# Two group-normalized residual convolutions, 3x3 then 5x5, on image batches

A Trainium2 kernel in raw Bass, and a series of changes to it. Each change is traced through the code, then its result is given.

The kernel walks `HALVES` image halves, and the 5x5 convolution of a half runs `LAG` = 3 steps behind its 3x3 convolution. The sync queue loads halves into `x_bands` (6 slots) and `x_own` (2 slots) and moves 3x3 results from `mid` into `mid_bands`, while the vector, scalar and gpsimd queues normalize, split pixels and weights into high and low parts, and add residuals. The tensor queue accumulates high-high, low-high and high-low products in PSUM banks 0 to 3 for the 3x3 and 4 to 7 for the 5x5. All order between queues comes from semaphores: a transfer adds 16, a compute instruction that signals adds 1, and slots are refilled behind counts such as `mid_made`.

## The inputs

The reference program's inputs, by name, type and shape:

~~~text
x: float32 [16, 32, 128, 128]
L0_conv_weight: float32 [32, 32, 3, 3]
L0_conv_threshold: float32 [1]
L1_conv_kernel: float32 [32, 32, 5, 5]
L1_conv_bias: float32 [32]
~~~

## The kernel

This version passes the check below. Parts that the changes do not touch are left out, as marked.

~~~python
from contextlib import ExitStack
import concourse.bass as bass
import concourse.mybir as mybir
F32 = mybir.dt.float32
F16 = mybir.dt.float16
U32 = mybir.dt.uint32
ALU = mybir.AluOpType
ACT = mybir.ActivationFunctionType
AX = mybir.AxisListType
C = 32
Q = 4
P = Q * C
K3, K5 = 3, 5
GROUP = 2
EPS = 1e-5
BANKS = 4
LAG = 3
ALONE = 8
MEMBERS = Q * GROUP
T3, T5 = K3 * K3, K5 * K5
X3_BANK, X5_BANK = 0, 4
X_SLOTS, MID_SLOTS = 2, 5
XB_SLOTS, MB_SLOTS = 6, 3
SPARE = 4
PIECES = 2
PIX = 2.0 ** 7
WTOP = 2.0 ** 14
def two_blocks(nc, x, w3_dram, thr_dram, w5_dram, bias_dram, mix_dram, out):
    N, _, H, W = x.shape
    HALVES = 2 * N
    STEPS = HALVES + LAG
    PITCH = W + 4
    A = H // (2 * Q * Q)
    R3, R5 = A * Q + K3 - 1, A * Q + K5 - 1
    with ExitStack() as ctx:
        def sbuf(name, shape, dt=F32):
            return ctx.enter_context(nc.sbuf_tensor(name, shape, dt))
        def sem(name):
            return ctx.enter_context(nc.semaphore(name))
        mv_dram = nc.dram_tensor("mv_scratch", (N, P, 2, 2), F32, kind="Internal").ap()
        x_bands = sbuf("x_bands", [P, XB_SLOTS, R3, W])
        mid_bands = sbuf("mid_bands", [P, MB_SLOTS, R5, W])
        x_own = sbuf("x_own", [P, X_SLOTS, BANKS, A * W])
# ... lines 44 to 90 left out
        psum = ctx.enter_context(nc.psum_tensor("psum", [P, 8, A * W], F32))
# ... lines 92 to 101 left out
        zeroed = sem("zeroed")
        w5_split = sem("w5_split")
        x_bands_in = [sem(f"x_bands_in{n}") for n in range(XB_SLOTS)]
        mid_bands_in = [sem(f"mid_bands_in{n}") for n in range(MB_SLOTS)]
        x_own_in = [sem(f"x_own_in{n}") for n in range(X_SLOTS)]
        out_stored = [sem(f"out_stored{n}") for n in range(MID_SLOTS)]
        x3_hi_go = sem("x3_hi_go")
        x3_lo_go = sem("x3_lo_go")
        bank3_go = sem("bank3_go")
        x5_hi_go = sem("x5_hi_go")
        x5_lo_go = sem("x5_lo_go")
        w3_go = sem("w3_go")
        apart_go = sem("apart_go")
        code_touched = sem("code_touched")
        c3_whole = sem("c3_whole")
        a5_whole = sem("a5_whole")
        high3_whole = sem("high3_whole")
        b5_whole = sem("b5_whole")
        members_mixed = sem("members_mixed")
        mv_ready = sem("mv_ready")
        mv_out = sem("mv_out")
        mv_in = sem("mv_in")
        mix_loaded = sem("mix_loaded")
# ... lines 125 to 147 left out
        def has3(s):
            return 0 <= s < HALVES
        def has5(s):
            return LAG <= s < HALVES + LAG
        def exchanged(s):
            if s == 2:
                return [("x", 2)]
            if not (LAG <= s < HALVES and s % 2):
                return []
            return [("mid", s // 2)] + ([("x", (s + 3) // 2)] if (s + 3) // 2 < N else [])
        EXCHANGES = [s for s in range(HALVES) if exchanged(s)]
        def exchange_number(s):
            return EXCHANGES.index(s) + 1
        LATE = HALVES - LAG - 1
        HALF_BANKS = BANKS // 2
        LAST = HALVES - 1
        LAST_GROUPS = (slice(HALF_BANKS, BANKS), slice(0, HALF_BANKS))
        def added_before(k, b):
            return BANKS * min(k, LATE) + HALF_BANKS * max(k - LATE, 0) + b
        def column(kind):
            return slice(0, 1) if kind == "x" else slice(1, 2)
        ROOTS = [("x", 0), ("x", 1), ("mid", 0)] + [stat for t in range(HALVES) for stat in exchanged(t)]
        MOVES = Q * Q + 2
        ON_SCALAR = range(1, LAG + 1)
        CLEARED = 4 + XB_SLOTS + 2 * MB_SLOTS
        def quad(q):
            return slice(q * C, (q + 1) * C)
        def own_rows(image, r, j):
            return image.rearrange("c (r i m j) w -> r j c (i m) w", r=2, i=BANKS, j=Q)[r, j]
        def as_rows(t, j, slot, banks=slice(0, BANKS)):
            return t[quad(j), slot, banks, :].rearrange("p i (m w) -> p (i m) w", w=W)
        def band(r, i, halo):
            first = A * Q * (BANKS * r + i) - halo
            return max(first, 0), min(first + A * Q + 2 * halo, H), max(-first, 0)
        def pad_rows(r, halo):
            return (0, slice(0, halo)) if r == 0 else (Q - 1, slice(A * Q + halo, A * Q + 2 * halo))
        def piece(h, i, j):
            first = A * i - (1 if j >= 2 and i else 0)
            last = A * (i + 1) + (1 if j < 2 and i + 1 < BANKS else 0)
            top = 2 + j + A * (first - A * i)
            return (mid_bands[quad(i), h % MB_SLOTS, top:top + A * (last - first - 1) + 1:A, :],
                    as_rows(mid, j, h % MID_SLOTS)[:, first:last, :])
        block = ctx.enter_context(nc.Block())
        @block.sync
        def _(sp):
            def load_own(h, behind=None, count=0):
                for j in range(Q):
                    if behind is not None and j == 1:
                        sp.wait_ge(behind, 16 * count)
                    sp.dma_start(as_rows(x_own, j, h % X_SLOTS), own_rows(x[h // 2], h % 2, j),
                                 ).then_inc(x_own_in[h % X_SLOTS], 16)
            def store_out(k, banks, quads=range(Q)):
                for j in quads:
                    sp.dma_start(own_rows(out[k // 2], k % 2, j)[:, A * banks.start:A * banks.stop, :],
                                 as_rows(mid, j, k % MID_SLOTS, banks)).then_inc(out_stored[k % MID_SLOTS], 16)
            def load_bands(h, behind=None, count=0):
                for i in range(Q):
                    if behind is not None and i == 1:
                        sp.wait_ge(behind, 16 * count)
                    y0, y1, at = band(h % 2, i, 1)
                    sp.dma_start(x_bands[quad(i), h % XB_SLOTS, at:at + y1 - y0, :], x[h // 2][:, y0:y1, :],
                                 ).then_inc(x_bands_in[h % XB_SLOTS], 16)
            def move_mid(h):
                sp.wait_ge(mid_made, PIECES * (h + 1))
                for i in range(Q):
                    for j in range(Q):
                        to, rows = piece(h, i, j)
                        sp.dma_start(to, rows).then_inc(mid_bands_in[h % MB_SLOTS], 16)
            def move_edges(n, source, to):
                sp.wait_ge(mid_made, PIECES * (2 * n + source + 1))
                for e in range(2):
                    if source < to:
                        sp.dma_start(mid_bands[quad(0), (2 * n + 1) % MB_SLOTS, e, :],
                                     mid[quad(2 + e), 2 * n % MID_SLOTS, BANKS - 1, (A - 1) * W:A * W],
                                     ).then_inc(mid_bands_in[(2 * n + 1) % MB_SLOTS], 16)
                    else:
                        sp.dma_start(mid_bands[quad(Q - 1), 2 * n % MB_SLOTS, 2 + A * Q + e, :],
                                     mid[quad(e), (2 * n + 1) % MID_SLOTS, 0, 0:W],
                                     ).then_inc(mid_bands_in[2 * n % MB_SLOTS], 16)
            for q in range(Q // 2):
                sp.dma_start(w3[quad(q), :, :], w3_dram.rearrange("i a b o -> i (a b) o")).then_inc(w3_loaded, 16)
            load_bands(0)
            load_bands(1, x_bands_in[0], Q)
            for q in range(Q):
                sp.dma_start(w5[quad(q), :, :], w5_dram.rearrange("i a b o -> i (a b) o")).then_inc(w_loaded, 16)
            load_bands(2, x_bands_in[1], Q)
            load_bands(3, x_bands_in[2], Q)
            load_own(0, x_bands_in[3], Q)
            load_own(1, x_own_in[0], Q)
            sp.wait_ge(mid_made, PIECES)
            load_own(2, x_own_in[1], Q)
            move_mid(0)
            move_edges(0, 1, 0)
            load_bands(4, mid_bands_in[0], MOVES)
            load_own(3, x_bands_in[4], Q)
            move_edges(0, 0, 1)
            load_bands(5, x_own_in[1], 2 * Q)
            move_mid(2)
            load_bands(6, mid_bands_in[2], Q * Q)
            load_bands(7, x_bands_in[0], 2 * Q)
            sp.wait_ge(a5_whole, 1)
            load_own(LAG + 1)
            move_edges(1, 1, 0)
            move_edges(1, 0, 1)
            move_mid(LAG)
            load_own(LAG + 2)
            load_bands(8)
            for s in range(LAG + 1, STEPS + 1):
                if has5(s - 1):
                    k = s - 1 - LAG
                    if k < LATE:
                        sp.wait_ge(out_added, BANKS * (k + 1))
                        store_out(k, slice(0, BANKS))
                    elif k == LAST:
                        for g, banks in enumerate(LAST_GROUPS):
                            sp.wait_ge(last_out, g + 1)
                            store_out(k, banks, range(Q // 2))
                    else:
                        sp.wait_ge(late_added, k - LATE + 1)
                        store_out(k, slice(HALF_BANKS, BANKS))
                        sp.wait_ge(out_added, added_before(k, HALF_BANKS))
                        store_out(k, slice(0, HALF_BANKS))
                if has3(s + XB_SLOTS - 1):
                    sp.wait_ge(norm1, s + 1)
                    load_bands(s + XB_SLOTS - 1)
                if has3(s):
# ... lines 274 to 279 left out
            for n in range(MID_SLOTS):
                sp.wait_ge(out_stored[n], 16 * Q * sum(1 if k < LATE else 2 for k in range(n, HALVES, MID_SLOTS)))
        @block.gpsimd
        def _(pool):
            for t in (x3_hi, x3_lo, x5_hi, x5_lo):
                nc.gpsimd.memset(t[:, :, 0:2], 0.0)
                nc.gpsimd.memset(t[:, :, PITCH - 2:PITCH], 0.0).then_inc(zeroed, 1)
            cleared = 4
            for n in range(XB_SLOTS):
                pool.wait_ge(zeroed, cleared)
                q, at = pad_rows(n % 2, 1)
                nc.gpsimd.memset(x_bands[quad(q), n, at, :], 0.0).then_inc(zeroed, 1)
                cleared += 1
            for n in range(MB_SLOTS):
                for r in range(2):
                    pool.wait_ge(zeroed, cleared)
                    q, at = pad_rows(r, 2)
                    nc.gpsimd.memset(mid_bands[quad(q), n, at, :], 0.0).then_inc(zeroed, 1)
                    cleared += 1
            pool.wait_ge(zeroed, CLEARED)
            pool.wait_ge(w5_bounded, 1)
            nc.gpsimd.tensor_scalar(w5[:, :, :], w5[:, :, :], wfac[:, 1:2], None, ALU.mult).then_inc(w5_scaled, 1)
            pool.wait_ge(w5_hi_made, 1)
            nc.gpsimd.tensor_tensor(s5_lo[:, :, :], w5[:, :, :], s5_hi[:, :, :], ALU.subtract).then_inc(w5_split, 1)
            pool.wait_ge(mid_made, PIECES * 2)
            for i in range(Q):
                for j in range(Q):
                    to, rows = piece(1, i, j)
                    pool.dma_start(to, rows).then_inc(mid1_moved, 16)
            def add_out(k, b):
                pool.wait_ge(conv5_out, added_before(k, b + 1))
                m = mid[:, k % MID_SLOTS, b, :]
                nc.gpsimd.tensor_tensor(m, m, conv_out[:, b, :], ALU.add).then_inc(out_added, 1)
            for k in range(LAST):
                for b in range(BANKS if k < LATE else HALF_BANKS):
                    add_out(k, b)
                if k == LATE + 1:
                    pool.wait_ge(bias_loaded, 16 * Q)
                    pool.wait_ge(norm2, HALVES)
                    m = mid[:, LAST % MID_SLOTS, :, :]
                    nc.gpsimd.tensor_scalar(m, m, bias[:, 0:1], None, ALU.add).then_inc(bias_added, 1)
        @block.scalar
        def _(act):
            def take_root(stat):
                act.wait_ge(var_ready, ROOTS.index(stat) + 1)
                at = column(stat[0])
                nc.scalar.activation(root[:, at], gvar[:, at], ACT.Sqrt).then_inc(root_ready, 1)
            def high3(h):
                act.wait_ge(norm1, h + 1)
                if h:
                    act.wait_ge(high3_whole, h)
                nc.scalar.activation(x3_hi[:, :, 2:2 + W], x_bands[:, h % XB_SLOTS, :, :], ACT.Copy).then_inc(hi3_done, 1)
                act.drain().then_inc(x3_hi_go, 1)
            def high3_first():
                act.wait_ge(scale_known, 1)
                act.wait_ge(zeroed, CLEARED)
                nc.scalar.activation(x3_hi[:, :, 2:2 + W], x_bands[:, 0, :, :], ACT.Identity,
                                     bias=nbias[:, 0:1], scale=gscale[:, 0:1]).then_inc(act_scaled, 1)
                act.wait_ge(act_scaled, 1)
                q, at = pad_rows(0, 1)
                nc.scalar.activation(x3_hi[quad(q), at, 2:2 + W], zeros[quad(q), 0:W].rearrange("p (a w) -> p a w", w=W),
                                     ACT.Copy).then_inc(hi3_done, 1)
                act.drain().then_inc(x3_hi_go, 1)
            def high5_first():
                nonlocal by_scalar
                by_scalar += 1
                act.wait_ge(scale_known, 3)
                act.wait_ge(mid_bands_in[0], 16 * MOVES)
                nc.scalar.activation(x5_hi[:, :, 2:2 + W], mid_bands[:, 0, :, :], ACT.Identity,
                                     bias=nbias[:, 1:2], scale=gscale[:, 1:2]).then_inc(act_scaled, 1)
                act.wait_ge(act_scaled, by_scalar)
                q, at = pad_rows(0, 2)
                nc.scalar.activation(x5_hi[quad(q), at, 2:2 + W], zeros[quad(q), :].rearrange("p (a w) -> p a w", w=W),
                                     ACT.Copy).then_inc(hi5_done, 1)
            def high_w5():
                act.wait_ge(w5_scaled, 1)
                nc.scalar.activation(s5_hi[:, :, :], w5[:, :, :], ACT.Copy).then_inc(w5_hi_made, 1)
            def high5(k):
                act.wait_ge(norm2, k + 1)
                if k:
                    act.wait_ge(a5_whole, k)
                nc.scalar.activation(x5_hi[:, :, 2:2 + W], mid_bands[:, k % MB_SLOTS, :, :], ACT.Copy).then_inc(hi5_done, 1)
            def scale_by(which, v):
                nonlocal by_scalar
                by_scalar += 1
                at = slice(which, which + 1)
                nc.scalar.activation(v, v, ACT.Identity, bias=nbias[:, at], scale=gscale[:, at]).then_inc(act_scaled, 1)
                act.wait_ge(act_scaled, by_scalar)
            def normalize3(h):
                act.wait_ge(scale_known, 1 if h < 2 else 2)
                act.wait_ge(x_bands_in[h % XB_SLOTS], 16 * Q * (h // XB_SLOTS + 1))
                act.wait_ge(bn_x, BANKS * (h + 1))
                scale_by(0, x_bands[:, h % XB_SLOTS, :, :])
                q, at = pad_rows(h % 2, 1)
                nc.scalar.activation(x_bands[quad(q), h % XB_SLOTS, at, :],
                                     zeros[quad(q), 0:W].rearrange("p (a w) -> p a w", w=W), ACT.Copy).then_inc(norm1, 1)
            def normalize5(k):
                n = k % MB_SLOTS
                act.wait_ge(scale_known, 3 + k // 2)
                act.wait_ge(mid_bands_in[n], 16 * (MOVES * (k // MB_SLOTS + 1) - (Q * Q if n == 1 else 0)))
                if k == 1:
                    act.wait_ge(mid1_moved, 16 * Q * Q)
                scale_by(1, mid_bands[:, n, :, :])
                q, at = pad_rows(k % 2, 2)
                nc.scalar.activation(mid_bands[quad(q), n, at, :],
                                     zeros[quad(q), :].rearrange("p (a w) -> p a w", w=W), ACT.Copy).then_inc(norm2, 1)
            def take_conv5(k, b):
                if k == 0 and b == 0:
                    act.wait_ge(bias_loaded, 16 * Q)
                act.wait_ge(b5_whole, k + 1)
                if k:
                    act.wait_ge(out_added, added_before(k - 1, b + 1))
                nc.scalar.activation(conv_out[:, b, :], psum[:, X5_BANK + b, :], ACT.Identity,
                                     bias=bias[:, 0:1], scale=unscale[:, 1:2]).then_inc(conv5_out, 1)
            def spread_stats(s):
                e = exchange_number(s)
                act.wait_ge(mv_ready, e)
                act.dma_start(mv_dram[e - 1], mv[:, :, :]).then_inc(mv_out, 16)
            def gather_stats(s):
                e = exchange_number(s)
                act.wait_ge(mv_out, 16 * e)
                act.dma_start(every_mv[:, :, :, :].rearrange("p q k v -> p (q k v)"),
                              mv_dram[e - 1:e].rearrange("a q k v -> a (q k v)").to_broadcast([P, 4 * P]),
                              ).then_inc(mv_in, 16)
# ... lines 404 to 415 left out
            for s in range(STEPS + 1):
# ... lines 417 to 423 left out
                if s == LAG:
                    act.wait_ge(w5_split, 1)
                if has5(s):
                    act.drain().then_inc(x5_hi_go, 1)
                if s == LAG:
                    spread_stats(s - 1)
# ... lines 430 to 460 left out
        def _(dve):
# ... lines 462 to 467 left out
            def own_step(ins):
                steps_w[0] += 1
                ins.then_inc(wchain, 1)
                dve.wait_ge(wchain, steps_w[0])
            def stat_step(ins):
                steps_g[0] += 1
                ins.then_inc(gstep, 1)
                dve.wait_ge(gstep, steps_g[0])
            def over_partitions(to, src):
                n = src.shape[1]
                own_step(nc.vector.tensor_copy(across[:, 0:n, :], src.unsqueeze(2).to_broadcast([P, n, C])))
                own_step(nc.vector.transpose(turned[:, 0:n, :].rearrange("p n c -> p (n c)"),
                                             across[:, 0:n, :].rearrange("p n c -> p (n c)")))
                own_step(nc.vector.tensor_reduce(to, turned[:, 0:n, :], AX.X, ALU.add))
            def largest(w, n):
                own_step(nc.vector.tensor_reduce(bound[:, n:n + 1], w[:, :, :].rearrange("p t o -> p (t o)"), AX.X,
                                                 ALU.max, apply_absolute_value=True))
            def power_of_two(n):
                at = slice(n, n + 1)
                own_step(nc.vector.tensor_scalar(power[:, at], total[:, at], 2.0 ** -100, None, ALU.max))
                own_step(nc.vector.tensor_scalar(power[:, at].bitcast(U32), power[:, at].bitcast(U32), 0x7F800000, None,
                                                 ALU.bitwise_and))
                own_step(nc.vector.reciprocal(wfac[:, at], power[:, at]))
                own_step(nc.vector.tensor_scalar(wfac[:, at], wfac[:, at], WTOP, None, ALU.mult))
            def undo_power(n):
                at = slice(n, n + 1)
                nc.vector.tensor_scalar(unscale[:, at], power[:, at], 1.0 / (WTOP * PIX), None, ALU.mult)
            def split_w3():
                own_step(nc.vector.tensor_scalar(w3n[:, :, :], w3n[:, :, :], wfac[:, 0:1], None, ALU.mult))
                own_step(nc.vector.tensor_copy(s3_hi[:, :, :], w3n[:, :, :]))
                nc.vector.tensor_tensor(s3_lo[:, :, :], w3n[:, :, :], s3_hi[:, :, :], ALU.subtract).then_inc(w3_go, 1)
            def setup3():
                dve.wait_ge(w3_loaded, 16 * Q)
# ... lines 501 to 516 left out
                undo_power(0)
            def stats_in(h, banks):
                dve.wait_ge(x_bands_in[h % XB_SLOTS], 16 * Q * (h // XB_SLOTS + 1))
                for b in banks:
                    rows = x_bands[:, h % XB_SLOTS, 1 + A * b:1 + A * (b + 1), :]
                    nc.vector.bn_stats(bn_in[:, h // 2 % 2, h % 2, b, :], rows.rearrange("p a w -> p (a w)")).then_inc(bn_x, 1)
            def aggregate(kind, n, told=None):
                if kind == "x":
                    dve.wait_ge(bn_x, BANKS * 2 * (n + 1))
                    src = bn_in[:, n % 2, :, :, :]
                else:
                    dve.wait_ge(bn_mid, BANKS * 2 * (n + 1))
                    src = bn_out[:, :, :, :]
                ins = nc.vector.bn_aggr(mv[:, 0 if kind == "x" else 1, :], src.rearrange("p r b k -> p (r b k)"))
                if told is not None:
                    ins.then_inc(told, 1)
            def set_apart(kind, n):
                at = 0 if kind == "x" else 1
                dve.wait_ge(bn_x if kind == "x" else bn_mid, BANKS * 2 * (n + 1))
                src = bn_in[:, n % 2, :, :, :] if kind == "x" else bn_out[:, :, :, :]
                stat_step(nc.vector.bn_aggr(mv[:, at, :], src.rearrange("p r b k -> p (r b k)")))
                dve.wait_ge(mix_loaded, 16)
                for v in range(2):
                    nc.vector.tensor_scalar(apart[:, v, :], which, mv[:, at, v:v + 1], None, ALU.mult).then_inc(apart_go, 1)
            def combine(stat):
                at = column(stat[0])
                dve.wait_ge(members_mixed, ROOTS.index(stat) + 1)
                stat_step(nc.vector.tensor_copy(members[:, :, :].rearrange("p v r -> p (v r)"), psum[:, X5_BANK, 0:2 * MEMBERS]))
                nc.vector.scalar_tensor_tensor(product[:, 0, 0:MEMBERS], members[:, 1, :], 1.0, ones[:, 0:MEMBERS],
                                               ALU.mult, ALU.mult, accum_out=sums[:, 0, at])
                stat_step(nc.vector.scalar_tensor_tensor(product[:, 1, 0:MEMBERS], members[:, 0, :], 1.0, ones[:, 0:MEMBERS],
                                                         ALU.mult, ALU.mult, accum_out=gmean[:, at]))
                stat_step(nc.vector.tensor_scalar(deviation[:, 0:MEMBERS], members[:, 0, :], float(MEMBERS), gmean[:, at],
                                                  ALU.mult, ALU.subtract))
                stat_step(nc.vector.scalar_tensor_tensor(product[:, 0, 0:MEMBERS], deviation[:, 0:MEMBERS], 1.0 / MEMBERS,
                                                         deviation[:, 0:MEMBERS], ALU.mult, ALU.mult,
                                                         accum_out=sums[:, 1, at]))
                nc.vector.scalar_tensor_tensor(gvar[:, at], sums[:, 0, at], EPS, sums[:, 1, at],
                                               ALU.add, ALU.add).then_inc(var_ready, 1)
# ... lines 556 to 568 left out
            def scale_of(stat):
                at = column(stat[0])
                dve.wait_ge(root_ready, ROOTS.index(stat) + 1)
                stat_step(nc.vector.reciprocal(rinv[:, at], root[:, at]))
                stat_step(nc.vector.tensor_tensor(newton[:, at], gvar[:, at], rinv[:, at], ALU.mult))
                stat_step(nc.vector.tensor_tensor(newton[:, at], newton[:, at], rinv[:, at], ALU.mult))
                stat_step(nc.vector.tensor_scalar(newton[:, at], newton[:, at], -0.5, 1.5, ALU.mult, ALU.add))
                stat_step(nc.vector.scalar_tensor_tensor(gscale[:, at], rinv[:, at], PIX, newton[:, at],
                                                         ALU.mult, ALU.mult))
                if stat[0] == "mid" or stat[1] < 2:
                    nc.vector.scalar_tensor_tensor(nbias[:, at], gmean[:, at], -1.0, gscale[:, at],
                                                   ALU.mult, ALU.mult).then_inc(scale_known, 1)
            def normalize3(h):
                dve.wait_ge(x_bands_in[h % XB_SLOTS], 16 * Q * (h // XB_SLOTS + 1))
                v = x_bands[:, h % XB_SLOTS if h else SPARE, :, :]
                nc.vector.tensor_scalar(v, x_bands[:, h % XB_SLOTS, :, :], gmean[:, 0:1], gscale[:, 0:1], ALU.subtract, ALU.mult).then_inc(scaled, 1)
                dve.wait_ge(scaled, h + 1 - (len(ON_SCALAR) if h else 0))
                q, at = pad_rows(h % 2, 1)
                pad = x_bands[quad(q), h % XB_SLOTS if h else SPARE, at, :]
                if h:
                    nc.vector.memset(pad, 0.0).then_inc(norm1, 1)
                else:
                    nc.vector.memset(pad, 0.0).then_inc(first_cleared, 1)
                    dve.wait_ge(first_cleared, 1)
                    nc.vector.drain().then_inc(norm1, 1)
            def normalize5_first():
                dve.wait_ge(mid_bands_in[0], 16 * MOVES)
                dve.wait_ge(hi5_done, 1)
                v = mid_bands[:, 0, :, :]
                nc.vector.tensor_scalar(v, v, gmean[:, 1:2], gscale[:, 1:2], ALU.subtract, ALU.mult).then_inc(mid_scaled, 1)
                dve.wait_ge(mid_scaled, 1)
                q, at = pad_rows(0, 2)
                nc.vector.memset(mid_bands[quad(q), 0, at, :], 0.0).then_inc(first_cleared, 1)
                dve.wait_ge(first_cleared, 2)
                nc.vector.drain().then_inc(norm2, 1)
            def low3(h):
                dve.wait_ge(hi3_done, h + 1)
                if h:
                    dve.wait_ge(c3_whole, h)
                nc.vector.tensor_tensor(x3_lo[:, :, 2:2 + W], x_bands[:, h % XB_SLOTS if h else SPARE, :, :], x3_hi[:, :, 2:2 + W],
                                        ALU.subtract).then_inc(x3_lo_go, 1)
            def low5(k):
                dve.wait_ge(hi5_done, k + 1)
                if k:
                    dve.wait_ge(b5_whole, k)
                nc.vector.tensor_tensor(x5_lo[:, :, 2:2 + W], mid_bands[:, k % MB_SLOTS, :, :], x5_hi[:, :, 2:2 + W],
                                        ALU.subtract).then_inc(x5_lo_go, 1)
            def take_conv3(h):
                if h >= MID_SLOTS:
                    dve.wait_ge(out_stored[h % MID_SLOTS], 16 * Q * (h // MID_SLOTS))
                dve.wait_ge(x_own_in[h % X_SLOTS], 16 * Q * (h // X_SLOTS + 1))
                dve.wait_ge(c3_whole, h + 1)
                each = BANKS // PIECES
                for p in range(PIECES):
                    at = slice(each * p, each * (p + 1))
                    nc.vector.scalar_tensor_tensor(mid[:, h % MID_SLOTS, at, :],
                                                   psum[:, X3_BANK + at.start:X3_BANK + at.stop, :], unscale[:, 0:1],
                                                   x_own[:, h % X_SLOTS, at, :], ALU.mult, ALU.add).then_inc(mid_made, 1)
                dve.drain().then_inc(bank3_go, 1)
            def stats_out(h):
                for b in range(BANKS):
                    dve.wait_ge(mid_made, PIECES * h + b * PIECES // BANKS + 1)
                    nc.vector.bn_stats(bn_out[:, h % 2, b, :], mid[:, h % MID_SLOTS, b, :]).then_inc(bn_mid, 1)
            def take_late(k):
                dve.wait_ge(b5_whole, k + 1)
                if k == LATE:
                    dve.wait_ge(bias_loaded, 16 * Q)
                    dve.wait_ge(out_added, BANKS * LATE)
                else:
                    dve.wait_ge(late_added, k - LATE)
                at = slice(HALF_BANKS, BANKS)
                nc.vector.tensor_scalar(conv_out[:, at, :], psum[:, X5_BANK + at.start:X5_BANK + at.stop, :],
                                        unscale[:, 1:2], bias[:, 0:1], ALU.mult, ALU.add).then_inc(late_out, 1)
            def add_late(k):
                dve.wait_ge(late_out, k - LATE + 1)
                m = mid[:, k % MID_SLOTS, HALF_BANKS:BANKS, :]
                nc.vector.tensor_tensor(m, m, conv_out[:, HALF_BANKS:BANKS, :], ALU.add).then_inc(late_added, 1)
            setup3()
            stats_in(0, range(BANKS))
            stats_in(1, range(BANKS))
            set_apart("x", 0)
            dve.wait_ge(w_loaded, 16 * Q)
            largest(w5, 1)
            dve.drain().then_inc(bank3_go, 1)
            combine(("x", 0))
            scale_of(("x", 0))
            dve.wait_ge(zeroed, CLEARED)
            normalize3(0)
            over_partitions(total[:, 1:2], bound[:, 1:2])
            power_of_two(1)
            undo_power(1)
            low3(0)
            nc.vector.drain().then_inc(w5_bounded, 1)
            stats_in(2, range(BANKS))
            stats_in(3, range(BANKS))
            set_apart("x", 1)
            take_conv3(0)
            low3(1)
            combine(("x", 1))
            scale_of(("x", 1))
            stats_out(0)
            take_conv3(1)
            low3(2)
            stats_out(1)
            set_apart("mid", 0)
            take_conv3(2)
# ... lines 675 to 694 left out
            for s in range(LAG + 1, STEPS):
# ... lines 696 to 716 left out
                if exchanged(s):
                    aggregate("mid", s // 2, None if len(exchanged(s)) > 1 else mv_ready)
                    if len(exchanged(s)) > 1:
                        aggregate("x", (s + 3) // 2, mv_ready)
                if has3(s + 1):
                    low3(s + 1)
            dve.wait_ge(b5_whole, LAST + 1)
            dve.wait_ge(bias_added, 1)
            for at in LAST_GROUPS:
                m = mid[:, LAST % MID_SLOTS, at, :]
                nc.vector.scalar_tensor_tensor(m, psum[:, X5_BANK + at.start:X5_BANK + at.stop, :], unscale[:, 1:2], m,
                                               ALU.mult, ALU.add).then_inc(last_out, 1)
        @block.tensor
        def _(pe):
            def columns(k, part=slice(None)):
                for dx in sorted(range(k), key=lambda d: abs(d - k // 2))[part]:
                    x0 = 2 - k // 2 + dx
                    yield dx, x0, max(0, 2 - x0), min(W, W + 2 - x0)
            def pairs(w, src, k, bank, start=False, every=None, part=slice(None)):
                for dx, x0, c0, c1 in columns(k, part):
                    for dy in range(1, k):
                        at = dx * k + k - 1 - dy
                        for i in range(Q):
                            for J in range(2):
                                top = 2 * J + dy
                                ins = nc.tensor.matmul(
                                    psum[2 * C * J:2 * C * (J + 1), bank + i, :].rearrange("p (a w) -> p a w", a=A)[:, :, c0:c1],
                                    w[quad(i), at:at + 2, :].rearrange("p t o -> p (t o)"),
                                    src[quad(i), top:top + A * (A - 1) + 1:A, x0 + c0:x0 + c1],
                                    start=start and dx == k // 2 and dy == 1, stop=True, skip_group_check=True,
                                    tile_position=(i * C, 2 * C * J))
                    if dx == 1 and every is not None:
                        pe.nop().then_inc(every, -1)
                return ins
            def singles(w, src, k, bank):
                for dx, x0, c0, c1 in columns(k):
                    for i in range(Q):
                        for j in range(Q):
                            dy = 0 if j % 2 == 0 else k - 1
                            at = dx * k + k - 1 - dy
                            ins = nc.tensor.matmul(
                                psum[quad(j), bank + i, :].rearrange("p (a w) -> p a w", a=A)[:, :, c0:c1], w[quad(i), at, :],
                                src[quad(i), j + dy:j + dy + A * (A - 1) + 1:A, x0 + c0:x0 + c1],
                                start=False, stop=True, skip_group_check=True, tile_position=(i * C, j * C))
                return ins
            def pairs3_high():
                pe.wait_ge(bank3_go, 1)
                pe.wait_ge(x3_hi_go, 1)
                pairs(s3_hi, x3_hi, K3, X3_BANK, start=True, every=x3_hi_go)
                pairs(s3_lo, x3_hi, K3, X3_BANK, every=bank3_go)
            def pairs3_low():
                pe.wait_ge(x3_lo_go, 1)
                pairs(s3_hi, x3_lo, K3, X3_BANK, every=x3_lo_go)
            def singles3():
                singles(s3_hi, x3_hi, K3, X3_BANK)
                singles(s3_lo, x3_hi, K3, X3_BANK).then_inc(high3_whole, 1)
                singles(s3_hi, x3_lo, K3, X3_BANK).then_inc(c3_whole, 1)
            def singles5():
                pe.wait_ge(x5_lo_go, 1)
                singles(s5_hi, x5_lo, K5, X5_BANK)
                singles(s5_hi, x5_hi, K5, X5_BANK)
                singles(s5_lo, x5_hi, K5, X5_BANK).then_inc(a5_whole, 1)
            def pairs5_low():
                pairs(s5_hi, x5_lo, K5, X5_BANK, every=x5_lo_go).then_inc(b5_whole, 1)
            def mix_members(stat):
                pe.wait_ge(apart_go, 2 * (ROOTS.index(stat) + 1))
                nc.tensor.matmul(psum[:, X5_BANK, 0:2 * MEMBERS], mix, apart[:, :, :].rearrange("p v r -> p (v r)"),
                                 start=True, stop=True).then_inc(members_mixed, 1)
            def keep_warm(n):
                for _ in range(n):
                    nc.tensor.matmul(psum[:, X5_BANK + 3, :], warm[:, 0:P], warm[:, :], start=True, stop=True)
            only = [pe.engine]
            step = pe.alloc_register("step")
            pe.reg_mov(step, 0)
            pe.br("fetch_second")
            with nc.body("lead_conv", valid_engines=only):
                pairs3_high()
                pairs3_low()
                singles3()
                pe.reg_add(step, step, 1)
                pe.br_eq(step, 1, on_true="lead_x1", on_false="lead_later")
            with nc.body("lead_x1", valid_engines=only):
                mix_members(("x", 1))
                keep_warm(4)
                pe.br("lead_conv")
            with nc.body("lead_later", valid_engines=only):
                pe.br_lt(step, LAG, on_true="lead_warm", on_false="lead_mid")
            with nc.body("lead_warm", valid_engines=only):
                keep_warm(8)
                pe.br("lead_conv")
            with nc.body("lead_start", valid_engines=only):
                pe.wait_ge(warm_set, 1)
                pe.wait_ge(mix_loaded, 16)
                mix_members(("x", 0))
                keep_warm(14)
                pe.wait_ge(w3_go, 1)
                pe.br("lead_conv")
            with nc.body("lead_mid", valid_engines=only):
                mix_members(("mid", 0))
                keep_warm(4)
                pe.br("lead_end")
            with nc.body("lead_end", valid_engines=only):
                pe.addr_align(256, offset=0, max_nops=0)
                pe.br("whole_step")
            with nc.body("whole_step", valid_engines=only):
                hint = pe.mark_branch_hint_location()
                pairs3_high()
                pairs3_low()
                pe.br("conv5")
            with nc.body("fetch_second", valid_engines=only):
                pe.nop().then_inc(code_touched, 1)
                pe.br("fetch_third")
            with nc.body("conv5", valid_engines=only):
                pe.wait_ge(x5_hi_go, 1)
                pairs(s5_hi, x5_hi, K5, X5_BANK, start=True, every=x5_hi_go)
                pe.br("conv5_more")
            with nc.body("fetch_third", valid_engines=only):
                pe.nop().then_inc(code_touched, 1)
                pe.br("fetch_fourth")
            with nc.body("conv5_more", valid_engines=only):
                pairs(s5_lo, x5_hi, K5, X5_BANK, part=slice(0, 3))
                pe.br("conv5_last")
            with nc.body("fetch_fourth", valid_engines=only):
                pe.nop().then_inc(code_touched, 1)
                pe.br("lead_start")
            with nc.body("conv5_last", valid_engines=only):
                pairs(s5_lo, x5_hi, K5, X5_BANK, part=slice(3, K5))
                pe.br_lt(step, HALVES, on_true="conv3_rest", on_false="conv5_rest")
            with nc.body("conv3_rest", valid_engines=only):
                singles3()
            with nc.body("conv5_rest", valid_engines=only):
                singles5()
                pe.reg_add(step, step, 1)
                pairs5_low()
                pe.br_lt(step, HALVES, on_true="whole_step", on_false="last_steps").branch_hint(hint)
            with nc.body("last_steps", valid_engines=only):
                pe.br_lt(step, STEPS, on_true="conv5", on_false="all_done")
            nc.switch_bb("all_done")
_INS = ["x", "L0_conv_weight", "L0_conv_threshold", "L1_conv_kernel", "L1_conv_bias"]
def kernel(**inputs):
# ... lines 857 to 861 left out
    for name in _INS:
# ... lines 863 to 866 left out
        args.append(nc.dram_tensor(name + "_dram", a.shape, mybir.dt.from_np(a.dtype), kind="ExternalInput").ap())
# ... lines 868 to 873 left out
    args.append(nc.dram_tensor("mix_dram", mix.shape, F32, kind="ExternalInput").ap())
    shape = arrays["x_dram"].shape
    args.append(nc.dram_tensor("out_dram", shape, F32, kind="ExternalOutput").ap())
# ... lines 877 to 879 left out
~~~

## The check

Each version is built for the chip and then run in the instruction-level simulator with its race detector on. The run must end, and the outputs must be finite and agree with the reference within bounds. A version can fail by a data race (a PSUM bank conflict among them), a semaphore race, a deadlock, NaN or inf, wrong values, a read of memory that it has not written, or a refusal by the build. The simulator fills memory that was never written with NaN and refuses most reads of bytes that still belong to an earlier tile.

## Change 1, to the kernel above

~~~diff
--- before.py
+++ after.py
@@ -23,6 +23,7 @@
 XB_SLOTS, MB_SLOTS = 6, 3
 SPARE = 4
 PIECES = 2
+IN_FLIGHT = 3
 PIX = 2.0 ** 7
 WTOP = 2.0 ** 14
 def two_blocks(nc, x, w3_dram, thr_dram, w5_dram, bias_dram, mix_dram, out):
@@ -190,26 +191,33 @@
         block = ctx.enter_context(nc.Block())
         @block.sync
         def _(sp):
-            def load_own(h, behind=None, count=0):
+            def landed(i, before, before_base, own, own_base):
+                if i < IN_FLIGHT:
+                    sp.wait_ge(before, 16 * (before_base + Q - IN_FLIGHT + i + 1))
+                else:
+                    sp.wait_ge(own, 16 * (own_base + i + 1 - IN_FLIGHT))
+            def load_own(h, behind=None):
                 for j in range(Q):
-                    if behind is not None and j == 1:
-                        sp.wait_ge(behind, 16 * count)
+                    if behind is not None:
+                        landed(j, *behind, x_own_in[h % X_SLOTS], Q * (h // X_SLOTS))
                     sp.dma_start(as_rows(x_own, j, h % X_SLOTS), own_rows(x[h // 2], h % 2, j),
                                  ).then_inc(x_own_in[h % X_SLOTS], 16)
             def store_out(k, banks, quads=range(Q)):
                 for j in quads:
                     sp.dma_start(own_rows(out[k // 2], k % 2, j)[:, A * banks.start:A * banks.stop, :],
                                  as_rows(mid, j, k % MID_SLOTS, banks)).then_inc(out_stored[k % MID_SLOTS], 16)
-            def load_bands(h, behind=None, count=0):
+            def load_bands(h, behind=None):
                 for i in range(Q):
-                    if behind is not None and i == 1:
-                        sp.wait_ge(behind, 16 * count)
+                    if behind is not None:
+                        landed(i, *behind, x_bands_in[h % XB_SLOTS], Q * (h // XB_SLOTS))
                     y0, y1, at = band(h % 2, i, 1)
                     sp.dma_start(x_bands[quad(i), h % XB_SLOTS, at:at + y1 - y0, :], x[h // 2][:, y0:y1, :],
                                  ).then_inc(x_bands_in[h % XB_SLOTS], 16)
-            def move_mid(h):
+            def move_mid(h, paced=False):
                 sp.wait_ge(mid_made, PIECES * (h + 1))
                 for i in range(Q):
+                    if paced and i > 1:
+                        sp.wait_ge(mid_bands_in[h % MB_SLOTS], 16 * Q * (i - 1))
                     for j in range(Q):
                         to, rows = piece(h, i, j)
                         sp.dma_start(to, rows).then_inc(mid_bands_in[h % MB_SLOTS], 16)
@@ -227,24 +235,25 @@
             for q in range(Q // 2):
                 sp.dma_start(w3[quad(q), :, :], w3_dram.rearrange("i a b o -> i (a b) o")).then_inc(w3_loaded, 16)
             load_bands(0)
-            load_bands(1, x_bands_in[0], Q)
+            load_bands(1, (x_bands_in[0], 0))
             for q in range(Q):
+                landed(q, x_bands_in[1], 0, w_loaded, 0)
                 sp.dma_start(w5[quad(q), :, :], w5_dram.rearrange("i a b o -> i (a b) o")).then_inc(w_loaded, 16)
-            load_bands(2, x_bands_in[1], Q)
-            load_bands(3, x_bands_in[2], Q)
-            load_own(0, x_bands_in[3], Q)
-            load_own(1, x_own_in[0], Q)
+            load_bands(2, (w_loaded, 0))
+            load_bands(3, (x_bands_in[2], 0))
+            load_own(0, (x_bands_in[3], 0))
+            load_own(1, (x_own_in[0], 0))
             sp.wait_ge(mid_made, PIECES)
-            load_own(2, x_own_in[1], Q)
-            move_mid(0)
+            load_own(2, (x_own_in[1], 0))
+            move_mid(0, paced=True)
             move_edges(0, 1, 0)
-            load_bands(4, mid_bands_in[0], MOVES)
-            load_own(3, x_bands_in[4], Q)
+            load_bands(4, (mid_bands_in[0], MOVES - Q))
+            load_own(3, (x_bands_in[4], 0))
             move_edges(0, 0, 1)
-            load_bands(5, x_own_in[1], 2 * Q)
-            move_mid(2)
-            load_bands(6, mid_bands_in[2], Q * Q)
-            load_bands(7, x_bands_in[0], 2 * Q)
+            load_bands(5, (x_own_in[1], Q))
+            move_mid(2, paced=True)
+            load_bands(6, (mid_bands_in[2], Q * Q - Q))
+            load_bands(7, (x_bands_in[0], Q))
             sp.wait_ge(a5_whole, 1)
             load_own(LAG + 1)
             move_edges(1, 1, 0)
~~~

The single wait ahead of each early load's second transfer becomes a sliding window of IN_FLIGHT transfers through `landed`, which also covers the w5 load, and `move_mid` gains a paced form for two calls. Two things are to be checked: whether every count `landed` waits for is reachable from transfers already queued, and whether no reuse of an `x_own` or `x_bands` slot relies on a partial count.

For `i < IN_FLIGHT`, `landed` waits for `before_base + Q - IN_FLIGHT + i + 1` transfers of the preceding group: 2, 3 and 4 of four. For `i` = 3 it waits for one of its own three. `load_bands(4, (mid_bands_in[0], MOVES - Q))` asks for 16, 17 and 18 of 18 queued moves. Every count is reachable.

`load_own(2, ...)` stands behind `sp.wait_ge(mid_made, PIECES)`, `load_own(3, ...)` behind the 4 in `move_edges(0, 1, 0)`, and `load_bands(6, ...)` behind the 6 in `move_mid(2, paced=True)`. Slot reuse rests on `mid_made`, not on partial counts.

`load_bands(0)` queues four transfers that each add 16 to `x_bands_in[0]`, and the first `landed` call waits for 32. The Trainium skill's page "DMA: Bandwidth & Descriptors" says that transfers in flight need not complete in issue order. Quads 0 and 1 can supply the 32, and so can quads 2 and 3: a semaphore race. The paced wait for 64 of 128 in `move_mid` has the same fault, but comes later. On a chip this wait only paces; `stats_in` still waits for 64, so no data would be harmed.

Verdict: it fails with a semaphore race.

Result: the version failed with a semaphore race.

~~~text
SemaphoreRace: SP (I-59) waits for semaphore $112 x_bands_in0 >= 32, which can be met by SP (I-54) (incremented it to 16), SP (I-55) (incremented it to 32) and also by SP (I-56) (incremented it to 48), SP (I-57) (incremented it to 64): on hardware the wait may pass after either.
~~~

## Change 2, to the kernel above

~~~diff
--- before.py
+++ after.py
@@ -112,7 +112,6 @@
         x5_lo_go = sem("x5_lo_go")
         w3_go = sem("w3_go")
         apart_go = sem("apart_go")
-        code_touched = sem("code_touched")
         c3_whole = sem("c3_whole")
         a5_whole = sem("a5_whole")
         high3_whole = sem("high3_whole")
@@ -227,24 +226,24 @@
             for q in range(Q // 2):
                 sp.dma_start(w3[quad(q), :, :], w3_dram.rearrange("i a b o -> i (a b) o")).then_inc(w3_loaded, 16)
             load_bands(0)
-            load_bands(1, x_bands_in[0], Q)
+            load_bands(1)
             for q in range(Q):
                 sp.dma_start(w5[quad(q), :, :], w5_dram.rearrange("i a b o -> i (a b) o")).then_inc(w_loaded, 16)
-            load_bands(2, x_bands_in[1], Q)
-            load_bands(3, x_bands_in[2], Q)
-            load_own(0, x_bands_in[3], Q)
-            load_own(1, x_own_in[0], Q)
+            load_bands(2)
+            load_bands(3)
+            load_own(0)
+            load_own(1)
             sp.wait_ge(mid_made, PIECES)
-            load_own(2, x_own_in[1], Q)
+            load_own(2)
             move_mid(0)
             move_edges(0, 1, 0)
-            load_bands(4, mid_bands_in[0], MOVES)
-            load_own(3, x_bands_in[4], Q)
+            load_bands(4)
+            load_own(3)
             move_edges(0, 0, 1)
-            load_bands(5, x_own_in[1], 2 * Q)
+            load_bands(5)
             move_mid(2)
-            load_bands(6, mid_bands_in[2], Q * Q)
-            load_bands(7, x_bands_in[0], 2 * Q)
+            load_bands(6)
+            load_bands(7)
             sp.wait_ge(a5_whole, 1)
             load_own(LAG + 1)
             move_edges(1, 1, 0)
@@ -728,12 +727,12 @@
                                                ALU.mult, ALU.add).then_inc(last_out, 1)
         @block.tensor
         def _(pe):
-            def columns(k, part=slice(None)):
-                for dx in sorted(range(k), key=lambda d: abs(d - k // 2))[part]:
+            def columns(k):
+                for dx in sorted(range(k), key=lambda d: abs(d - k // 2)):
                     x0 = 2 - k // 2 + dx
                     yield dx, x0, max(0, 2 - x0), min(W, W + 2 - x0)
-            def pairs(w, src, k, bank, start=False, every=None, part=slice(None)):
-                for dx, x0, c0, c1 in columns(k, part):
+            def pairs(w, src, k, bank, start=False, every=None):
+                for dx, x0, c0, c1 in columns(k):
                     for dy in range(1, k):
                         at = dx * k + k - 1 - dy
                         for i in range(Q):
@@ -771,6 +770,10 @@
                 singles(s3_hi, x3_hi, K3, X3_BANK)
                 singles(s3_lo, x3_hi, K3, X3_BANK).then_inc(high3_whole, 1)
                 singles(s3_hi, x3_lo, K3, X3_BANK).then_inc(c3_whole, 1)
+            def pairs5_high():
+                pe.wait_ge(x5_hi_go, 1)
+                pairs(s5_hi, x5_hi, K5, X5_BANK, start=True, every=x5_hi_go)
+                pairs(s5_lo, x5_hi, K5, X5_BANK)
             def singles5():
                 pe.wait_ge(x5_lo_go, 1)
                 singles(s5_hi, x5_lo, K5, X5_BANK)
@@ -788,7 +791,7 @@
             only = [pe.engine]
             step = pe.alloc_register("step")
             pe.reg_mov(step, 0)
-            pe.br("fetch_second")
+            pe.br("lead_start")
             with nc.body("lead_conv", valid_engines=only):
                 pairs3_high()
                 pairs3_low()
@@ -815,32 +818,15 @@
                 mix_members(("mid", 0))
                 keep_warm(4)
                 pe.br("lead_end")
-            with nc.body("lead_end", valid_engines=only):
-                pe.addr_align(256, offset=0, max_nops=0)
-                pe.br("whole_step")
+            nc.switch_bb("lead_end")
+            pe.addr_align(256, offset=0, max_nops=0)
+            pe.br("whole_step")
             with nc.body("whole_step", valid_engines=only):
                 hint = pe.mark_branch_hint_location()
                 pairs3_high()
                 pairs3_low()
-                pe.br("conv5")
-            with nc.body("fetch_second", valid_engines=only):
-                pe.nop().then_inc(code_touched, 1)
-                pe.br("fetch_third")
             with nc.body("conv5", valid_engines=only):
-                pe.wait_ge(x5_hi_go, 1)
-                pairs(s5_hi, x5_hi, K5, X5_BANK, start=True, every=x5_hi_go)
-                pe.br("conv5_more")
-            with nc.body("fetch_third", valid_engines=only):
-                pe.nop().then_inc(code_touched, 1)
-                pe.br("fetch_fourth")
-            with nc.body("conv5_more", valid_engines=only):
-                pairs(s5_lo, x5_hi, K5, X5_BANK, part=slice(0, 3))
-                pe.br("conv5_last")
-            with nc.body("fetch_fourth", valid_engines=only):
-                pe.nop().then_inc(code_touched, 1)
-                pe.br("lead_start")
-            with nc.body("conv5_last", valid_engines=only):
-                pairs(s5_lo, x5_hi, K5, X5_BANK, part=slice(3, K5))
+                pairs5_high()
                 pe.br_lt(step, HALVES, on_true="conv3_rest", on_false="conv5_rest")
             with nc.body("conv3_rest", valid_engines=only):
                 singles3()
~~~

The early sync-queue loads lose their pacing waits, the conv5 blocks are merged into one, and the fetch blocks and `code_touched` go, with `lead_end` opened by `nc.switch_bb`. Two things are to be checked: whether each load into a reused `x_own` or `x_bands` slot follows that slot's last read, and whether the tensor queue's branches and fall-throughs from `lead_start` to `all_done` keep the matmul order.

`load_own(2)` refills slot 0 behind `sp.wait_ge(mid_made, PIECES)`; the two instructions of `take_conv3(0)` that read the slot raise that count to 2. `move_edges(0, 1, 0)` waits for 4, so `load_own(3)` follows `take_conv3(1)`, and `load_bands(4)` overwrites `SPARE` after `low3(0)`, whose `x3_lo_go` precedes `c3_whole` = 1. `move_mid(2)` waits for 6 ahead of `load_bands(6)` and `load_bands(7)`; `high3_first`, `normalize3(0)` and `low3(1)` all end before `mid_made` reaches 4. Each dropped wait stood at its load's second transfer, behind the first, so it did not order that first transfer.

`lead_start` branches to `lead_conv`, which runs three times: `step` 1 goes through `lead_x1`, 2 through `lead_warm`, 3 through `lead_mid` to `lead_end`, which branches to `whole_step`. `conv5` is now the next block, and `whole_step` falls into it as `conv3_rest` falls into `conv5_rest`. `pairs5_high` issues the `s5_lo` columns in the order that `slice(0, 3)` and `slice(3, K5)` gave. `conv5` runs for `step` 3 to `STEPS - 1`, which is `HALVES` times, before `all_done`.

Verdict: it passes the check.

Result: the version passed the check.

## Change 3, on top of change 2

~~~diff
--- before.py
+++ after.py
@@ -206,9 +206,11 @@
                     y0, y1, at = band(h % 2, i, 1)
                     sp.dma_start(x_bands[quad(i), h % XB_SLOTS, at:at + y1 - y0, :], x[h // 2][:, y0:y1, :],
                                  ).then_inc(x_bands_in[h % XB_SLOTS], 16)
-            def move_mid(h):
+            def move_mid(h, paced=False):
                 sp.wait_ge(mid_made, PIECES * (h + 1))
                 for i in range(Q):
+                    if paced and i > 1:
+                        sp.wait_ge(mid_bands_in[h % MB_SLOTS], 16 * Q * (i - 1))
                     for j in range(Q):
                         to, rows = piece(h, i, j)
                         sp.dma_start(to, rows).then_inc(mid_bands_in[h % MB_SLOTS], 16)
@@ -229,21 +231,21 @@
             load_bands(1)
             for q in range(Q):
                 sp.dma_start(w5[quad(q), :, :], w5_dram.rearrange("i a b o -> i (a b) o")).then_inc(w_loaded, 16)
-            load_bands(2)
-            load_bands(3)
-            load_own(0)
-            load_own(1)
+            load_bands(2, x_bands_in[1], Q)
+            load_bands(3, x_bands_in[2], Q)
+            load_own(0, x_bands_in[3], Q)
+            load_own(1, x_own_in[0], Q)
             sp.wait_ge(mid_made, PIECES)
-            load_own(2)
+            load_own(2, x_own_in[1], Q)
             move_mid(0)
             move_edges(0, 1, 0)
-            load_bands(4)
-            load_own(3)
+            load_bands(4, mid_bands_in[0], MOVES)
+            load_own(3, x_bands_in[4], Q)
             move_edges(0, 0, 1)
-            load_bands(5)
+            load_bands(5, x_own_in[1], 2 * Q)
             move_mid(2)
-            load_bands(6)
-            load_bands(7)
+            load_bands(6, mid_bands_in[2], Q * Q)
+            load_bands(7, x_bands_in[0], 2 * Q)
             sp.wait_ge(a5_whole, 1)
             load_own(LAG + 1)
             move_edges(1, 1, 0)
~~~

Most early loads from `load_bands(2)` on get their waits behind the preceding transfers back, and `move_mid` gains a `paced` option that defaults to off. Two things are to be checked: whether each restored count, such as MOVES on `mid_bands_in[0]`, is reached by transfers issued before the sync queue waits, and whether loads into reused `x_bands` and `x_own` slots stay behind their last readers.

`load_bands(2, x_bands_in[1], Q)` sends one transfer and then waits for 64, the sum of the four from `load_bands(1)`. The waits on `x_bands_in[2]`, `x_bands_in[3]`, `x_own_in[0]`, `x_own_in[1]` and `x_bands_in[4]` also ask 64 of four queued. On `mid_bands_in[0]`, `move_mid(0)` queues 16 and `move_edges(0, 1, 0)` 2, making `MOVES` = 18. `load_bands(5, ...)` asks 8 of halves 1 and 3, `load_bands(6, ...)` 16 of `move_mid(2)`, `load_bands(7, ...)` 8 of halves 0 and 6. Each is the whole sum queued, so no subset meets it. The Trainium skill's page "DMA: Bandwidth & Descriptors" says DMA engines do not wait on semaphores, so queued transfers land. `paced` is False in these `move_mid` calls.

`load_own(2, ...)` follows `mid_made` = 2, raised by both reads in `take_conv3(0)`. `move_edges(0, 1, 0)` waits for 4, past `take_conv3(1)` and the `SPARE` read in `low3(0)`, before `load_own(3, ...)` and `load_bands(4, ...)`. `move_mid(2)` waits for 6, past `high3_first`, `normalize3(0)` and `low3(1)`, before slots 0 and 1 of `x_bands` refill.

Verdict: it passes the check.

Result: the version passed the check.
